# A change to a kernel

A Trainium2 kernel in raw Bass. Each change is traced through the code before it is run; then its result is given, and at the end why.

## The inputs

From the reference program:

~~~python
kernel_name = 'mk_xattn_ffn_d2_seqx_r8_640e4c'
~~~

The reference program's inputs, by name, type and shape:

~~~text
x: float32 [2, 256, 512]
ctx_4096: float32 [2, 512, 512]
mask_1x1xSxS2_ff0: float32 [1, 1, 256, 512]
L0_xattn_x1_scale: float32 [1]
L0_xattn_x1_zp: float32 [1]
L0_xattn_x2_scale: float32 [1]
L0_xattn_x2_zp: float32 [1]
L0_ffn_w_gate: float32 [1376, 512]
L0_ffn_w_up: float32 [1376, 512]
L0_ffn_w_down: float32 [512, 1376]
L1_xattn_q_proj_w: float32 [4096, 512]
L1_xattn_k_proj_w: float32 [1024, 512]
L1_xattn_v_proj_w: float32 [1024, 512]
L1_xattn_o_proj_w: float32 [512, 4096]
L1_xattn_q_norm_w: float32 [128]
L1_xattn_k_norm_w: float32 [128]
L1_ffn_router_w: float32 [512, 16]
L1_ffn_router_b: float32 [16]
L1_ffn_router_bias: float32 [16]
L1_ffn_ew1: float32 [16, 512, 128]
L1_ffn_eb1: float32 [16, 128]
L1_ffn_ew2: float32 [16, 512, 128]
L1_ffn_eb2: float32 [16, 128]
L1_ffn_ew3: float32 [16, 128, 512]
L1_ffn_eb3: float32 [16, 512]
L1_ffn_sw1: float32 [512, 256]
L1_ffn_sb1: float32 [256]
L1_ffn_sw2: float32 [512, 256]
L1_ffn_sb2: float32 [256]
L1_ffn_sw3: float32 [256, 512]
L1_ffn_sb3: float32 [512]
~~~

## The kernel

This version passes the check below. Parts that the changes do not touch are left out, as marked.

~~~python
import concourse.bass as bass
from concourse import mybir
from contextlib import ExitStack
F32 = mybir.dt.float32
F16 = mybir.dt.float16
BF16 = mybir.dt.bfloat16
I32 = mybir.dt.int32
U16 = mybir.dt.uint16
ALU = mybir.AluOpType
ACT = mybir.ActivationFunctionType
AX = mybir.AxisListType
P = 128
B, SQ, D = 2, 256, 512
# ... lines 14 to 16 left out
KD = D // P
MT = KV // P
F = 1376
FT = (F + P - 1) // P
QB = 32
NCH = 3 * FT
H, HK, DH = 32, 8, 128
R = H // HK
NE, NS, INTER = 16, 2, 128
EX = NE + NS
# ... lines 27 to 31 left out
SW = 64.0
SXW = SX * SW
SINT = 2.0 ** -8
SP = 1024.0
RAW = 4
LATE = 5
KB = 4
KW = 4
WS = FT
ER = 3
SC = 6
class Chain:
    def __init__(self, eng, sem):
        self.eng, self.sem, self.n, self.k = eng, sem, 0, 0
    def mark(self, ins):
        ins.then_inc(self.sem, 1)
        self.n, self.k = self.n + 1, self.k + 1
        return self.n
    def link(self, ins):
        self.eng.wait_ge(self.sem, self.mark(ins))
    def wait(self, value):
        self.eng.wait_ge(self.sem, value)
    def loop(self, lo, hi, per, body):
        base, k = self.n, self.k
        with self.eng.Fori(lo, hi) as i:
            self.n = base + (i - lo) * per
            body(i)
            assert self.k - k == per, (self.k - k, per)
# ... lines 60 to 64 left out
def plain_loop(eng, lo, hi, body):
    with eng.Fori(lo, hi) as i:
        body(i)
# ... lines 68 to 72 left out
def block_kernel(nc, x, ctx, ctx_t, quant_par, ident_in, ffn_w, kv_w, mask, norm_w, wq, wo,
                 router_w, router_b, moe_w, moe_b, moe_b3, tri_in, out):
    es = ExitStack()
    with es:
        arena = es.enter_context(nc.sbuf_tensor("arena", [P, 204 * 256], F32))
        def carve(kib, shape, dtype=F32):
            n = 1
            for s in shape:
                n *= s
            words = n if dtype in (F32, I32) else n // 2
            start = int(kib * 256)
            v = arena[:, start:start + words]
            if dtype != F32:
                v = v.bitcast(dtype)
            if len(shape) == 2:
                v = v.rearrange("p (a b) -> p a b", a=shape[0])
            if len(shape) == 3:
                v = v.rearrange("p (a b c) -> p a b c", a=shape[0], b=shape[1])
            return v
# ... lines 92 to 96 left out
        vv = [carve(72, (MT, HK * DH), F16), carve(88, (MT, HK * DH), F16)]
        ctx_t_raw = carve(88, (KD, KV))
        ctx_raw = carve(150, (MT, D))
        q2 = carve(166, (MT, D), BF16)
        q1 = carve(174, (NT, D), BF16)
        q1t = carve(178, (KD, TOK), BF16)
        wf = [carve(104, (WS, D), F16), carve(115, (WS, D), F16)]
        kw_raw = carve(126, (KD, D))
        kw = [carve(134, (2, KD * D), F16), carve(142, (2, KD * D), F16)]
        up = carve(150, (FT, TOK))
        gate = carve(172, (FT, TOK))
        upq, gateq = carve(150, (FT, TOK), I32), carve(172, (FT, TOK), I32)
# ... lines 109 to 119 stand in the diff
        aq = [carve(134, (2, KD * D), F16), carve(142, (2, KD * D), F16)]
        ao = [carve(126, (2, R * D), F16), carve(194, (2, R * D), F16)]
        sc = carve(150, (R, SKV))
        ph = carve(8, (R, 2, D), F16)
        pt = [carve(108, (2 * KD, R * P), F16), carve(158, (2 * KD, R * P), F16)]
        sqa = carve(190, (1, D))
        qn = carve(192, (1, D))
        qt = [carve(116, (R, P), F16), carve(117, (R, P), F16)]
        ot = [carve(118, (R, P), F16), carve(119, (R, P), F16)]
        mk = carve(104, (2, SKV))
        me_raw = carve(172, (ER, 3 * D))
# ... lines 131 to 176 left out
        den = small("den", [R])
        rden = small("rden", [R])
        mb = small("mb", [2, EX])
        mbs = small("mbs", [2, EX])
        def one(v, i):
            return v[:, bass.ds(i, 1)].squeeze(1) if not isinstance(i, int) else v[:, i]
        def cols(v, a, n):
            return v[:, bass.ds(a, n)]
        ps = es.enter_context(nc.psum_tensor("ps", [P, 8, 512], F32))
        def bank(i):
# ... lines 187 to 192 stand in the diff
        def sem(name):
            assert name not in names
            names.add(name)
            return es.enter_context(nc.semaphore(name))
        in_x, in_par, in_ctx, in_ctt = sem("in_x"), sem("in_par"), sem("in_ctx"), sem("in_ctt")
        in_raw, in_kw, in_mask, in_aq, in_ao = sem("in_raw"), sem("in_kw"), sem("in_mask"), sem("in_aq"), sem("in_ao")
        in_me, in_mp, stored = sem("in_me"), sem("in_mp"), sem("stored")
        own_v, own_a, own_g = sem("own_v"), sem("own_a"), sem("own_g")
        const_g, const_v = sem("const_g"), sem("const_v")
        var_ready, rstd_ready = sem("var_ready"), sem("rstd_ready")
# ... lines 203 to 208 left out
        xn_ready, xt_ps, xt_hi, xt_lo = sem("xn_ready"), sem("xt_ps"), sem("xt_hi"), sem("xt_lo")
        ct_sc, ct_hi, ct_lo, kw_sc, kw_hi, kw_lo = sem("ct_sc"), sem("ct_hi"), sem("ct_lo"), sem("kw_sc"), sem("kw_hi"), sem("kw_lo")
        k_ps, k_sq, k_ms, k_rs, k_nm, k_hi, k_lo = (sem("k_ps"), sem("k_sq"), sem("k_ms"), sem("k_rs"),
                                                    sem("k_nm"), sem("k_hi"), sem("k_lo"))
        k_tr = [sem("k_tr0"), sem("k_tr1")]
        v_ps, v_cp, v_lo = sem("v_ps"), sem("v_cp"), sem("v_lo")
        w_inv, w_div, w_mag, w_rnd, w_deq, w_t, w_hi, w_lo = (sem("w_inv"), sem("w_div"), sem("w_mag"), sem("w_rnd"), sem("w_deq"),
                                                       sem("w_t"), sem("w_hi"), sem("w_lo"))
        f_ps, f_cp = sem("f_ps"), sem("f_cp")
# ... lines 218 to 237 left out
        def _(sp):
# ... lines 239 to 245 left out
            def ring(n):
                if not isinstance(n, int) or n >= 1:
                    sp_wait(in_raw, n * 16)
                if not isinstance(n, int) or n >= RAW:
                    sp_wait(w_deq, n - RAW + 1)
                sp.dma_start(one(raw, n % RAW), one(ffn_w, n)).then_inc(in_raw, 16)
            def kw_load(c):
                if c >= 1:
                    sp.wait_ge(kw_lo, KD * c)
                sp.dma_start(kw_raw, kv_w[(c + 2) % KW]).then_inc(in_kw, 16)
# ... lines 256 to 260 left out
            plain_loop(sp, RAW, FT + 5, ring)
            kw_load(3)
            plain_loop(sp, FT + 5, NCH, ring)
# ... lines 264 to 270 left out
            sp.wait_ge(k_ps, 2 * MT)
# ... lines 272 to 282 left out
            def load_q(g):
                sp_wait(aw_lo, g * 8 - 4)
                src = wq[g] if isinstance(g, int) else wq[bass.ds(g, 1)].squeeze(0)
                sp.dma_start(aq_raw[:, 0], src).then_inc(in_aq, 16)
            def load_o(g):
                sp_wait(aw_lo, g * 8)
                src = wo[g] if isinstance(g, int) else wo[bass.ds(g, 1)].squeeze(0)
                sp.dma_start(ao_raw[:, 0], src).then_inc(in_ao, 16)
# ... lines 291 to 326 left out
            plain_loop(sp, 2, HK - 2, four_turns)
# ... lines 328 to 330 left out
            def expert_weights(e):
# ... lines 332 to 334 left out
                src = moe_w[w] if isinstance(w, int) else moe_w[bass.ds(w, 1)].squeeze(0)
                sp.dma_start(one(me_raw, e % ER), src).then_inc(in_me, 16)
            plain_loop(sp, ER, EX - 1, expert_weights)
# ... lines 338 to 343 left out
        def _(g):
# ... lines 345 to 352 left out
            def ct_low(k):
                g.wait_ge(ct_hi, k + 1)
                g.tensor_tensor(ct[1][:, k], ctx_t_raw[:, k], ct[0][:, k], ALU.subtract).then_inc(ct_lo, 1)
            def kw_scale(c, k):
                if k == 0:
                    g.wait_ge(in_kw, 16 * (c + 1))
                g.tensor_scalar(kw_raw[:, k], kw_raw[:, k], SW, 1.0, ALU.mult, ALU.mult).then_inc(kw_sc, 1)
            def kw_low(c, k):
                g.wait_ge(kw_hi, KD * c + k + 1)
                g.tensor_tensor(kw[1][:, c % 2, k * D:(k + 1) * D], kw_raw[:, k], kw[0][:, c % 2, k * D:(k + 1) * D],
                                ALU.subtract).then_inc(kw_lo, 1)
            def kw_split(c):
                for k in range(KD):
                    kw_scale(c, k)
                for k in range(KD):
                    kw_low(c, k)
            def divide(n):
                g.wait_ge(w_inv, n + 1)
                v = one(raw, n % RAW).rearrange("p (a b) -> p a b", b=QB)
                s = one(dsi, n % SC).unsqueeze(2).broadcast_to([P, D // QB, QB])
                g.tensor_tensor(v, v, s, ALU.mult).then_inc(w_div, 1)
            def scale_back(n):
# ... lines 375 to 383 stand in the diff
                    divide(n + 2)
# ... lines 385 to 391 stand in the diff
                if u >= 2:
                    g.wait_ge(k_nm, u - 1)
                g.tensor_tensor(rk[:, u % 2], ss[:, u % 2], nh[:, 0:R], ALU.pow).then_inc(k_rs, 1)
            def k_low(u):
                g.wait_ge(k_hi, u + 1)
                g.tensor_tensor(ks[:, u % 2, :, DH:2 * DH], quarters(kn0[:, 0]), ks[:, u % 2, :, 0:DH],
                                ALU.subtract).then_inc(k_lo, 1)
            ct_low(0)
            for k in range(KD):
                kw_scale(0, k)
            for k in range(1, KD):
                ct_low(k)
            for k in range(KD):
                kw_low(0, k)
            rstd(1)
            divide(0)
            divide(1)
            v_low(0)
            for k in range(KD):
                kw_scale(1, k)
            divide(2)
            v_low(1)
            kw_low(1, 0)
            kw_low(1, 1)
            v_low(2)
            kw_low(1, 2)
# ... lines 418 to 426 stand in the diff
                if k < KD - 1:
# ... lines 428 to 449 stand in the diff
                if i % 2 == 0 and u >= 0:
                    k_pow(u)
                    if u >= 1:
                        k_low(u - 1)
            for u in range(3, 2 * MT):
                k_pow(u)
                k_low(u - 1)
            k_low(2 * MT - 1)
            def attention_split(g_, part, half, between=None):
                pieces = []
                for k in (2 * half, 2 * half + 1):
                    src = (aq_raw, ao_raw)[part][:, 0, k * D:(k + 1) * D]
                    lo, hi = (cols(one(w, g_ % 2), k * D, D) for w in ((aq, ao)[part][1], (aq, ao)[part][0]))
                    pieces.append((k, src, lo, hi))
                    if k == 0:
                        wait_apart(g, (in_aq, in_ao)[part], (g_ + 1) * 16, (const_g, 2))
                    g.tensor_scalar(src, src, SW, 1.0, ALU.mult, ALU.mult).then_inc(aw_sc, 1)
                if between:
                    between()
                for k, src, lo, hi in pieces:
                    g.wait_ge(aw_hi, g_ * 8 + part * 4 + k + 1)
                    g.tensor_tensor(lo, src, hi, ALU.subtract).then_inc(aw_lo, 1)
# ... lines 472 to 499 left out
            with g.Fori(1, HK - 1) as j:
                for s in range(1, 5):
                    attention_step(j, s)
            def low_in(e, q):
                g.wait_ge(m_hi_in, e + 1)
                g.tensor_tensor(me[1][:, q, 0:2 * D], one(me_raw, e % ER)[:, 0:2 * D], me[0][:, q, 0:2 * D],
                                ALU.subtract).then_inc(m_lo_in, 1)
            def low_out(e, q):
                g.wait_ge(m_hi_out, e + 1)
                g.tensor_tensor(me[1][:, q, 2 * D:3 * D], one(me_raw, e % ER)[:, 2 * D:3 * D],
                                me[0][:, q, 2 * D:3 * D], ALU.subtract).then_inc(m_lo_out, 1)
# ... lines 511 to 521 left out
            plain_loop(g, 1, EX // 2, expert_turn)
            low_out(EX - 1, 1)
        @block.scalar
        def _(a):
            def copy(out_, in_, scale=1.0, bias=0.0):
                return a.activation(out_, in_, ACT.Copy, scale=scale, bias=bias)
# ... lines 528 to 533 left out
            for k in range(KD):
                copy(ctx_t_raw[:, k], ctx_t_raw[:, k], SX).then_inc(ct_sc, 1)
                a.wait_ge(ct_sc, k + 1)
                copy(ct[0][:, k], ctx_t_raw[:, k]).then_inc(ct_hi, 1)
            def kw_high(c, pieces=range(KD)):
                for k in pieces:
                    a.wait_ge(kw_sc, KD * c + k + 1)
                    if c >= 2:
                        a.wait_ge(v_ps, (c - 1) * MT)
                    copy(kw[0][:, c % 2, k * D:(k + 1) * D], kw_raw[:, k]).then_inc(kw_hi, 1)
            for k in range(KD):
                a.wait_ge(q1t_ps, k + 1)
                copy(q1t[:, k], bank(k).bitcast(BF16)[:, 0:TOK]).then_inc(q1t_ready, 1)
            kw_high(0)
# ... lines 548 to 551 left out
            def hidden_high(n, scale):
                for k in range(KD):
                    a.wait_ge(xt_ps, KD * n + k + 1)
                    copy(xt[0][:, k], hidden_bank(n, k), scale).then_inc(xt_hi, 1)
            def round_weights(n):
                w = one(raw, n % RAW)
                a.wait_ge(w_div, n + 1)
                copy(w, w, 1.0, MAGIC).then_inc(w_mag, 1)
                a.wait_ge(w_mag, n + 1)
                copy(w, w, 1.0, -MAGIC).then_inc(w_rnd, 1)
            def v_out(u):
                c, m = u // MT, u % MT
                src = bank(2 + u % 2 if u < MT else 4)
                a.wait_ge(v_ps, u + 1)
# ... lines 566 to 583 stand in the diff
                if u >= 2:
                    a.wait_ge(k_tr[u % 2], 16 * (u // 2))
                copy(ks[:, u % 2, :, 0:DH], quarters(kn0[:, 0])).then_inc(k_hi, 1)
            v_out(0)
            round_weights(0)
            v_out(1)
            round_weights(1)
            kw_high(1, [0, 1])
            v_out(2)
            kw_high(1, [2, 3])
            round_weights(2)
            for u in range(3, MT - 1):
                v_out(u)
            hidden_high(0, 1.0)
            v_out(MT - 1)
            v_out(MT)
            def weight_high(n):
# ... lines 601 to 607 stand in the diff
            def tile_turn(n, dst):
                weight_high(n + 1)
                round_weights(n + 3)
                tile_out(n, dst)
            weight_high(0)
            for n in range(FT):
                tile_turn(n, up)
                if n >= 4 and n % 2 == 0:
                    v_out(MT + n // 2 - 1)
# ... lines 617 to 635 stand in the diff
                gate_sigmoid(i)
                if i < FT - 1:
                    weight_high(2 * FT + i + 1)
                if i < FT - 3:
                    round_weights(2 * FT + i + 3)
                u = i // 2
                if i % 2 and u < 5:
# ... lines 643 to 652 stand in the diff
                copy(cols(one((aq, ao)[part][0], g_ % 2), k * D, D),
                     (aq_raw, ao_raw)[part][:, 0, k * D:(k + 1) * D]).then_inc(aw_hi, 1)
            def out_high(i):
                a.wait_ge(o_int, i + 1)
                copy(one(og[0], i), one(gateq, i), SINT).then_inc(o_hi, 1)
            plain_loop(a, 0, FT, out_high)
            for k in range(4):
                attention_high(0, 0, k)
            for i in range(2):
                a.wait_ge(k_tr[i], 16 * MT)
            def tile_high(t):
                a.wait_ge(h_ps, t + 1)
                copy(xt[0][:, :, t * P:(t + 1) * P], quarters(bank(6 + t % 2)), SX).then_inc(h_hi, 1)
            def q_square(u):
                a.wait_ge(a_q, u + 1)
                a.activation(sqa[:, 0], bank(4), ACT.Square).then_inc(a_sq, 1)
            def q_high(u):
                a.wait_ge(a_qt, u + 1)
                copy(qt[0], quarters(bank(5)), nws[:, 0:1]).then_inc(a_qh, 1)
            def o_high(u):
                a.wait_ge(a_o, u + 1)
                copy(ot[0], quarters(bank(6)), 1.0 / SP).then_inc(a_oh, 1)
            def p_high(u, h):
# ... lines 676 to 678 left out
                copy(ph[:, h, 0], sc[:, h]).then_inc(a_ph, 1)
# ... lines 680 to 711 left out
            with a.Fori(1, HK - 1) as j:
                for s in range(1, 5):
                    attention_step(j, s)
            def scale(e):
                wait_apart(a, in_me, (e + 1) * 16, (in_ctt, 16))
                copy(one(me_raw, e % ER), one(me_raw, e % ER), SW).then_inc(m_sc, 1)
            def high_in(e, q):
# ... lines 719 to 721 left out
                copy(me[0][:, q, 0:2 * D], one(me_raw, e % ER)[:, 0:2 * D]).then_inc(m_hi_in, 1)
            def high_out(e, q):
# ... lines 724 to 726 left out
                copy(me[0][:, q, 2 * D:3 * D], one(me_raw, e % ER)[:, 2 * D:3 * D]).then_inc(m_hi_out, 1)
# ... lines 728 to 744 left out
            for t in range(NT):
                a.wait_ge(xe_ps, t + 1)
                copy(xt[0][:, :, t * P:(t + 1) * P], quarters(bank(t)), SX).then_inc(xe_hi, 1)
            a.wait_ge(r_sub, 1)
            a.activation(lg, lg, ACT.Exp).then_inc(r_exp, 1)
            def gates_out():
                a.wait_ge(g_t, 1)
                copy(gt[0:NE + 1, 0], bank(1)[0:NE + 1, :]).then_inc(g_c, 1)
            def expert_step(j, s):
# ... lines 754 to 763 left out
                copy(ht[0][:, q], hv[:, q], 2.0 ** -16).then_inc(m_hh, 1)
# ... lines 765 to 772 left out
            with a.Fori(2, EX // 2 - 1) as j:
# ... lines 774 to 778 left out
        def _(pe):
# ... lines 780 to 785 left out
            for k in range(KD):
                for t in range(NT):
                    mm = pe.transpose(bank(k).bitcast(BF16)[:, t * P:(t + 1) * P], q1[:, t, k * P:(k + 1) * P],
                                      identb[:, :])
                mm.then_inc(q1t_ps, 1)
            pe.wait_ge(const_g, 2)
            for b in range(B):
                pe.wait_ge(q2_ready, b + 1)
                for k in range(KD):
                    mm = pe.matmul(bank(6 + b), ones[:, :], q2[:, b * KD + k], start=k == 0, stop=k == KD - 1)
                mm.then_inc(col_ps, 1)
            pe.wait_ge(q1t_ready, KD)
            for t in range(NT):
                for k in range(KD):
                    mm = pe.matmul(bank(2)[:, t:t + 1], q1t[:, k, t * P:(t + 1) * P], ones[:, 0:1],
                                   start=k == 0, stop=k == KD - 1)
            mm.then_inc(row_ps, 1)
            for t in range(NT):
                for k in range(KD):
                    mm = pe.matmul(bank((4, 5, 0, 1)[t]), q1t[:, k, t * P:(t + 1) * P], q2[:, t // 2 * KD + k],
                                   start=k == 0, stop=k == KD - 1)
                mm.then_inc(x1_ps, 1)
# ... lines 808 to 812 left out
            def hidden_transposes(n):
                pe.wait_ge(xn_ready, n + 1)
                for k in range(KD):
                    for t in range(NT):
                        mm = pe.transpose(hidden_bank(n, k)[:, t * P:(t + 1) * P], xn[:, t, k * P:(k + 1) * P], ident[:, :])
                    mm.then_inc(xt_ps, 1)
            def kv_product(c, m, dst):
                for k in range(KD):
                    lhs = [cols(h[:, k], m * P, P) for h in ct]
                    rhs = [cols(one(h, c), k * D, D) for h in kw]
                    mm = product(dst, lhs, rhs, k == 0, k == KD - 1)
                return mm
            def v_unit(u):
                c, m = u // MT, u % MT
                pe.wait_ge(kw_lo, KD * (c + 1))
                if u >= MT:
                    pe.wait_ge(v_cp, u)
                elif u >= 2:
                    pe.wait_ge(v_cp, u - 1)
                kv_product(c, m, bank(2 + u % 2 if u < MT else 4)).then_inc(v_ps, 1)
            def k_unit(u):
                c, m = u // MT, u % MT
# ... lines 835 to 841 stand in the diff
                v_unit(u)
            spread(0)
            for u in range(4, MT - 1):
                v_unit(u)
            hidden_transposes(0)
            v_unit(MT - 1)
            pe.wait_ge(xt_lo, 1)
# ... lines 849 to 858 stand in the diff
                n = base + i
                pe.wait_ge(w_lo, n + 1)
                if not isinstance(n, int) or n >= 2:
                    pe.wait_ge(f_cp, n - 1)
                for k in range(KD):
                    lhs = [cols(one(h, i), k * P, P) for h in wf]
                    mm = product(bank(odd), lhs, [h[:, k] for h in xt], k == 0, k == KD - 1)
                mm.then_inc(f_ps, 1)
            def step(base, i, odd):
                weight_transposes(base + i + 1)
                tile(base, i, odd)
            pe.wait_ge(xt_lo, KD)
            pe.wait_ge(v_cp, MT)
            weight_transposes(0)
            for i in range(3):
                step(0, i, i % 2)
            for j in range(1, FT // 2):
# ... lines 876 to 893 stand in the diff
                if u < 4:
                    weight_transposes(2 * FT + 3 + 2 * u)
            k_unit(5)
            spread(3)
            for u in range(6, 2 * MT):
                k_unit(u)
            spread(4)
            def down(i, t, first=False, last=False):
                lhs = [cols(one(h, i), t * P, P) for h in og]
                return product(bank(t), lhs, [one(h, i) for h in wf], first, last)
# ... lines 904 to 907 left out
            def down_tile(t):
                for i in range(FT - LATE, FT):
                    pe.wait_ge(o_lo, i + 1)
                    mm = down(i, t, last=i == FT - 1)
                mm.then_inc(d_ps, 1)
            def tile_transposes(t):
                pe.wait_ge(h_nm, t + 1)
                if t >= 2:
                    pe.wait_ge(h_lo, t - 1)
                for k in range(KD):
# ... lines 918 to 926 stand in the diff
            down_tile(2)
            tile_transposes(1)
            def q_unit(j, s):
                u, par_ = 4 * j + s, (j + s // 4) % 2
                if s % 4 == 0:
                    pe.wait_ge(aw_lo, (j + s // 4) * 8 + 4)
                if not isinstance(j, int) or u >= 1:
                    pe.wait_ge(a_qn, u)
                t = s % 4
                if isinstance(j, int) and u < NT:
                    pe.wait_ge(h_lo, u + 1)
                for k in range(KD):
                    rhs = [cols(one(h, par_), k * D, D) for h in aq]
                    mm = product(bank(4), [h[:, k, t * P:(t + 1) * P] for h in xt], rhs, k == 0, k == KD - 1)
                mm.then_inc(a_q, 1)
            def q_transposes(u):
# ... lines 943 to 945 left out
                for h in range(R):
                    mm = pe.transpose(bank(5)[:, h * P:(h + 1) * P], qn[:, 0, h * P:(h + 1) * P], ident[:, :])
                mm.then_inc(a_qt, 1)
            def scores(j, s):
# ... lines 950 to 954 left out
                for h in range(R):
# ... lines 956 to 959 left out
                    rhs = [cols(one(kt, 2 * (grp) + i), b * SKV, SKV) for i in range(2)]
                    product(bank(h), [w[:, h] for w in qt], rhs, True, True).then_inc(a_s, 1)
            def values(j, s):
# ... lines 963 to 969 left out
                for k in range(KD):
                    lhs = [cols(w[:, b * KD + k], grp * DH, DH) for w in vv]
                    rhs = [pt[s % 2][:, i * KD + k] for i in range(2)]
                    mm = product(bank(6), lhs, rhs, k == 0, k == KD - 1)
                mm.then_inc(a_o, 1)
            def project(j, s):
# ... lines 976 to 981 left out
                for h in range(R):
                    rhs = [cols(one(w, par_), h * D, D) for w in ao]
                    mm = product(bank(7), [w[:, h] for w in ot], rhs, h == 0, h == R - 1)
                mm.then_inc(a_y, 1)
# ... lines 986 to 1005 left out
            with pe.Fori(1, HK - 1) as j:
# ... lines 1007 to 1010 left out
            def expert_transposes(t):
                pe.wait_ge(xe_ready, t + 1)
                for k in range(KD):
                    mm = pe.transpose(bank(t)[:, k * P:(k + 1) * P], xn[:, t, k * P:(k + 1) * P], ident[:, :])
                mm.then_inc(xe_ps, 1)
            def hidden(e, q, pieces=((0, TOK),)):
# ... lines 1017 to 1019 left out
                for lo, hi in pieces:
                    for i in range(2):
                        if not isinstance(e, int) and i == 1:
                            pe.wait_ge(g_c, 1)
                        for k in range(KD):
                            lhs = [w[:, q, i * D + k * P:i * D + (k + 1) * P] for w in me]
                            mm = product(bank(2 * q + i)[:, lo:hi], lhs, [h[:, k, lo:hi] for h in xt], k == 0, k == KD - 1)
                        if hi == TOK:
                            mm.then_inc(m_h, 1)
# ... lines 1029 to 1056 left out
            for t in range(NT):
                for k in range(KD):
                    for i in range(2):
                        for w in range(2):
                            mm = pe.matmul(bank(7)[:, t * NE:(t + 1) * NE], xt[i][:, k, t * P:(t + 1) * P], rw[w][:, k],
                                           start=k + i + w == 0, stop=k == KD - 1 and i + w == 2)
            mm.then_inc(r_ps, 1)
# ... lines 1064 to 1071 left out
            for t in range(NT):
                mm = pe.transpose(bank(1)[0:NE + 1, t * P:(t + 1) * P], gts[:, t, 1:EX], ident[:, :])
            mm.then_inc(g_t, 1)
            with pe.Fori(1, EX // 2 - 1) as j:
# ... lines 1076 to 1080 left out
        def _(v):
# ... lines 1082 to 1086 left out
            def stt(out_, x_, s_, y_, o1, o2):
                return v.scalar_tensor_tensor(out_, x_, s_, y_, o1, o2)
# ... lines 1089 to 1094 left out
            ts(nws[:, 0:1], nws[:, 0:1], SW / DH ** 0.5, ALU.mult).then_inc(const_v, 1)
# ... lines 1096 to 1105 left out
            def block_maxima(n):
                v.wait_ge(in_raw, 16 * (n + 1))
                src = one(raw, n % RAW).rearrange("p (a b) -> p a b", b=QB)
                return own.mark(v.tensor_reduce(one(dsc, n % SC), src, AX.X, ALU.max, apply_absolute_value=True))
            def scales(n, maxima):
                own.wait(maxima)
                s = one(dsc, n % SC)
                return own.mark(ts(s, s, 1.0 / 7.0, ALU.mult, TINY, ALU.max))
            def inverse_scales(n, scaled):
                own.wait(scaled)
                v.reciprocal(one(dsi, n % SC), one(dsc, n % SC)).then_inc(w_inv, 1)
            def block_scales(n):
# ... lines 1118 to 1124 stand in the diff
            own.wait(own.n)
            for t in range(NT):
                own.mark(v.bn_aggr(mv[:, t], st6[:, t]))
            own.wait(own.n)
            norm_var()
            v.wait_ge(rstd_ready, 1)
            own.link(ts(rq[:, :], rs[:, :], inv1, ALU.mult))
            for t in range(NT):
                own.mark(ts(xn[:, t], xres[:, t], mv[:, t, 0:1], ALU.subtract, rq[:, t:t + 1], ALU.mult))
            own.wait(own.n)
            own.link(ts(flat(xn), flat(xn), par[:, 2:3], ALU.add, MAGIC, ALU.add))
            own.link(ts(flat(xn), flat(xn), MAGIC, ALU.max, MAGIC + 255.0, ALU.min))
            ts(flat(q1), flat(xn), MAGIC + 128.0, ALU.subtract).then_inc(q1_ready, 1)
# ... lines 1138 to 1142 left out
            for b in range(B):
                half = flat(ctx_raw[:, b * KD:(b + 1) * KD])
                ts(flat(q2[:, b * KD:(b + 1) * KD]), half, MAGIC + 255.0, ALU.min, MAGIC + 128.0, ALU.subtract)\
                    .then_inc(q2_ready, 1)
            for t in range(NT):
                v.wait_ge(col_ps, t // 2 + 1)
                stt(xres[:, t], bank(6 + t // 2), c1, xres[:, t], ALU.mult, ALU.add).then_inc(col_added, 1)
# ... lines 1150 to 1152 left out
            for t in range(NT):
                v.wait_ge(row_added, t + 1)
                v.wait_ge(x1_ps, t + 1)
                own.link(stt(xres[:, t], bank((4, 5, 0, 1)[t]), s12, xres[:, t], ALU.mult, ALU.add))
# ... lines 1157 to 1161 left out
            def normalise(k):
                v.wait_ge(rstd_ready, k + 1)
                for t in range(NT):
                    i = ts(xn[:, t], xres[:, t], mv[:, t, 0:1], ALU.subtract, rs[:, t:t + 1], ALU.mult)
# ... lines 1166 to 1171 left out
            def extrema(src, col):
                own.mark(v.tensor_reduce(mm2[:, 0, bass.ds(col, 1)], src, AX.X, ALU.max))
                own.mark(v.tensor_reduce(mm2[:, 1, bass.ds(col, 1)], src, AX.X, ALU.min, negate=True))
# ... lines 1175 to 1177 left out
            def parameters(k, n, factor):
# ... lines 1179 to 1191 left out
                own.link(ts(z, z, MAGIC + QMAX, ALU.min, MAGIC, ALU.subtract))
# ... lines 1193 to 1197 left out
                v.wait_ge(par_ready, k + 1)
            def clip(dst, k):
                return ts(dst, dst, aqp[:, k, 1:2], ALU.max, aqp[:, k, 2:3], ALU.min)
            parameters(0, NT, 1.0)
            own.link(ts(flat(xn), flat(xn), aqp[:, 0, 0:1], ALU.mult, MAGIC, ALU.add))
            own.link(clip(flat(xn), 0))
            ts(flat(xn), flat(xn), MAGIC, ALU.subtract, SINT, ALU.mult).then_inc(xn_ready, 1)
            def hidden_low(n, scale):
                for k in range(KD):
                    v.wait_ge(xt_hi, KD * n + k + 1)
                    stt(xt[1][:, k], hidden_bank(n, k), scale, xt[0][:, k], ALU.mult, ALU.subtract).then_inc(xt_lo, 1)
# ... lines 1209 to 1214 stand in the diff
            def weights(n, between=None):
                m = block_maxima(n + 3)
                weight_low(n)
                m = scales(n + 3, m)
                if between:
                    between()
                inverse_scales(n + 3, m)
            def integer(dst, src, k):
                return ts(dst, src, aqp[:, k, 0:1], ALU.mult, aqp[:, k, 2:3], ALU.min)
            def with_tiles(base, after, per):
                def turn(i):
                    weights(base + i, lambda: after(i - 2))
                weights(base + 1)
                own.loop(2, FT, 2 + per, turn)
                weights(base + FT)
# ... lines 1230 to 1232 left out
            def up_after(i):
                v.wait_ge(f_cp, i + 1)
                extrema(one(up, i), i)
            def gate_after(i):
                v.wait_ge(f_cp, FT + i + 1)
                extrema(one(gate, i), i)
                integer(one(upq, i), one(up, i), 1).then_inc(u_q, 1)
            weights(0)
# ... lines 1241 to 1256 left out
            weights(2 * FT + 1)
            for i in range(2, FT):
                gate_front(i)
                gated(i - 2)
                if i + 3 >= FT:
                    weight_low(2 * FT + i)
                    least(i - 2, gs_done)
                else:
                    weights(2 * FT + i, lambda: least(i - 2, gs_done))
                if i % 2 and i >= 3:
                    k_mean(i // 2 - 1)
# ... lines 1268 to 1274 stand in the diff
            def product_int(i):
                integer(gateq[:, i], gate[:, i], 3).then_inc(p_int, 1)
            def times_up(i):
                v.wait_ge(p_int, i + 1)
                v.wait_ge(u_q, i + 1)
                v.tensor_tensor_reduce(gate[:, i], gateq[:, i], upq[:, i], 1.0, -3.0e38, ALU.mult, ALU.max,
                                       mm2[:, 0, i:i + 1]).then_inc(p_done, 1)
# ... lines 1282 to 1291 stand in the diff
                integer(gateq[:, i], gate[:, i], 4).then_inc(o_int, 1)
            def out_low(i):
                v.wait_ge(o_hi, i + 1)
                stt(og[1][:, i], gateq[:, i], SINT, og[0][:, i], ALU.mult, ALU.subtract).then_inc(o_lo, 1)
            out_int(0)
            for i in range(FT):
# ... lines 1298 to 1303 stand in the diff
                v.wait_ge(h_out, t + 1)
                own.link(v.bn_stats(st6[:, t], xres[:, t]))
                own.link(v.bn_aggr(mv[:, t], st6[:, t]))
                ts(ve[:, t:t + 1], mv[:, t, 1:2], EPS, ALU.add).then_inc(h_var, 1)
            def tile_norm(t):
                v.wait_ge(h_rs, t + 1)
                ts(xn[:, t], xres[:, t], mv[:, t, 0:1], ALU.subtract, rs[:, t:t + 1], ALU.mult).then_inc(h_nm, 1)
            def tile_low(t):
                v.wait_ge(h_hi, t + 1)
                piece = [w[:, :, t * P:(t + 1) * P] for w in xt]
                stt(piece[1], quarters(bank(6 + t % 2)), SX, piece[0], ALU.mult, ALU.subtract).then_inc(h_lo, 1)
# ... lines 1315 to 1322 left out
            def q_mean(u):
                v.wait_ge(a_sq, u + 1)
                own.link(v.tensor_reduce(ss[:, 0], quarters(sqa[:, 0]), AX.X, ALU.add))
                ts(ss[:, 0], ss[:, 0], 1.0 / DH, ALU.mult, EPS * SXW * SXW, ALU.add).then_inc(a_ms, 1)
            def q_norm(u):
# ... lines 1328 to 1330 left out
                tt(quarters(qn[:, 0]), quarters(bank(4)), rk[:, 0].unsqueeze(2).broadcast_to([P, R, DH]),
                   ALU.mult).then_inc(a_qn, 1)
            def q_low(u):
                v.wait_ge(a_qh, u + 1)
                stt(qt[1], quarters(bank(5)), nws[:, 0:1], qt[0], ALU.mult, ALU.subtract).then_inc(a_ql, 1)
            def o_low(u):
                v.wait_ge(a_oh, u + 1)
                stt(ot[1], quarters(bank(6)), 1.0 / SP, ot[0], ALU.mult, ALU.subtract).then_inc(a_ol, 1)
            def add_out(j, s):
                t = s % 4
                v.wait_ge(a_y, 4 * j + s + 1)
                stt(xres[:, t], bank(7), 1.0 / SXW, xres[:, t], ALU.mult, ALU.add).then_inc(a_x, 1)
# ... lines 1343 to 1349 left out
            def p_low(u, h):
                v.wait_ge(a_ph, 4 * u + h + 1)
                tt(ph[:, h, 1], sc[:, h], ph[:, h, 0], ALU.subtract).then_inc(a_pl, 1)
# ... lines 1353 to 1397 left out
            own.link(ts(flat(rw_raw), flat(rw_raw), SW, ALU.mult))
            v.tensor_copy(flat(rw[0]), flat(rw_raw)).then_inc(r_ws, 1)
            v.wait_ge(r_ws, 1)
            tt(flat(rw[1]), flat(rw_raw), flat(rw[0]), ALU.subtract).then_inc(r_ws, 1)
# ... lines 1402 to 1413 left out
            def expert_norm(k, lo, hi):
                v.wait_ge(rstd_ready, k + 1)
                for t in range(lo, hi):
                    ts(xn[:, t], xres[:, t], mv[:, t, 0:1], ALU.subtract, rs[:, t:t + 1], ALU.mult).then_inc(xe_ready, 1)
            def expert_low(t):
                v.wait_ge(xe_hi, t + 1)
                piece = [w[:, :, t * P:(t + 1) * P] for w in xt]
                stt(piece[1], quarters(bank(t)), SX, piece[0], ALU.mult, ALU.subtract).then_inc(xe_lo, 1)
# ... lines 1422 to 1440 left out
            def expert_hidden(j, s):
                e, q = 2 * j + s, s % 2
                v.wait_ge(m_sg, e + 1)
                stt(hu[:, q], bank(2 * q), mbs[:, 0, bass.ds(expert_at(e), 1)], sg[:, q], ALU.add, ALU.mult).then_inc(m_u, 1)
                v.wait_ge(m_u, e + 1)
                v.wait_ge(m_h, 2 * e + 2)
                stt(hv[:, q], bank(2 * q + 1), mbs[:, 1, bass.ds(expert_at(e), 1)], hu[:, q], ALU.add, ALU.mult)\
                    .then_inc(m_v, 1)
            def expert_step(j, s, hidden_done=False):
# ... lines 1450 to 1453 left out
                stt(ht[1][:, q], hv[:, q], 2.0 ** -16, ht[0][:, q], ALU.mult, ALU.subtract).then_inc(m_hl, 1)
# ... lines 1455 to 1458 left out
            own.link(stt(lg, bank(7)[:, 0:NT * NE].rearrange("p (a b) -> p a b", a=NT), 1.0 / SXW, rb, ALU.mult, ALU.add))
            own.link(v.tensor_reduce(lmax, lg, AX.X, ALU.max))
            tt(lg, lg, over(lmax, NE), ALU.subtract).then_inc(r_sub, 1)
# ... lines 1462 to 1467 left out
            def ranks(dst, src, n):
                ra, rb_ = (w[:, :, 0:n * n].rearrange("p t (a b) -> p t a b", a=n) for w in (rt_a, rt_b))
                mine = src.unsqueeze(3).broadcast_to([P, NT, n, n])
                other = src.unsqueeze(2).broadcast_to([P, NT, n, n])
# ... lines 1472 to 1487 left out
            def expert_add(j, s):
                e = 2 * j + s
                for t in range(NT):
                    v.wait_ge(m_y, e * NT + t + 1)
                    stt(xres[:, t], bank(4 + t), gsc[:, t, bass.ds(expert_at(e), 1)], xres[:, t], ALU.mult, ALU.add)\
                        .then_inc(m_x, 1)
            expert_step(0, 0, True)
            def best(src, dst):
                own.link(v.tensor_reduce(top, src, AX.X, ALU.max))
                own.link(tt(dst, src, over(top, NE), ALU.is_equal))
# ... lines 1498 to 1501 left out
            own.link(stt(masked, rank, -4.0e30, masked, ALU.mult, ALU.add))
# ... lines 1503 to 1511 left out
            with v.Fori(1, EX // 2 - 1) as j:
# ... lines 1513 to 1518 left out
def kernel(**inputs):
# ... lines 1520 to 1544 left out
    wq = get["L1_xattn_q_proj_w"].T.reshape(KD, P, HK, R * DH).transpose(2, 1, 0, 3).reshape(HK, P, KD * D)
# ... lines 1546 to 1571 left out
~~~

## The check

Each version is built for the chip and then run in the instruction-level simulator with its race detector on. The run must end, and the outputs must be finite and agree with the reference within bounds. A version can fail by a data race, a semaphore race, a deadlock, NaN or inf, wrong values, a read of memory that it has not written, or a refusal by the build. The simulator fills memory that was never written with NaN and refuses most reads of bytes that still belong to an earlier tile.

## Change 1, to the kernel above

~~~diff
--- before.py
+++ after.py
@@ -109,11 +109,11 @@
         s16 = carve(10, (2, TOK), U16)
         og = [carve(150, (FT, TOK), F16), carve(161, (FT, TOK), F16)]
         raw = carve(194, (RAW, D))
-        deq = carve(202, (1, D))
+        deq = [carve(202, (D,)), carve(8, (D,))]
         sq0 = carve(16, (2, D))
         ks = carve(20, (2, R, 2 * DH), F16)
-        kn0 = carve(8, (1, D))
-        vf = carve(182, (2, D))
+        kn0 = carve(126, (1, D))
+        vf = [carve(182, (2, D)), carve(12, (2, D))]
         sig = carve(12, (2, TOK))
         aq_raw = carve(24, (1, KD * D))
         ao_raw = carve(32, (1, R * D))
@@ -187,6 +187,8 @@
             return one(ps, i)
         def hidden_bank(n, k):
             return bank(k + (KB if n == 0 else 0))
+        def key_bank(u):
+            return bank((0, 4, 5, 6)[u % KB])
         def quarters(v):
             return v.rearrange("p (a b) -> p a b", a=4)
         names = set()
@@ -375,9 +377,9 @@
                 g.wait_ge(w_rnd, n + 1)
                 v = one(raw, n % RAW).rearrange("p (a b) -> p a b", b=QB)
                 s = one(dsc, n % SC).unsqueeze(2).broadcast_to([P, D // QB, QB])
-                if not isinstance(n, int) or n >= 1:
-                    g.wait_ge(w_t, n)
-                g.tensor_tensor(deq[:, 0].rearrange("p (a b) -> p a b", b=QB), v, s, ALU.mult).then_inc(w_deq, 1)
+                if n >= 2:
+                    g.wait_ge(w_t, n - 1)
+                g.tensor_tensor(deq[n % 2].rearrange("p (a b) -> p a b", b=QB), v, s, ALU.mult).then_inc(w_deq, 1)
             def weights(n):
                 scale_back(n)
                 if n + 2 < NCH:
@@ -385,7 +387,7 @@
             def v_low(u):
                 g.wait_ge(v_cp, u + 1)
                 c, m = u // MT, u % MT
-                g.tensor_tensor(cols(vv[1][:, m], c * D, D), vf[:, u % 2], cols(vv[0][:, m], c * D, D),
+                g.tensor_tensor(cols(vv[1][:, m], c * D, D), vf[c][:, u % 2], cols(vv[0][:, m], c * D, D),
                                 ALU.subtract).then_inc(v_lo, 1)
             def k_pow(u):
                 g.wait_ge(k_ms, u + 1)
@@ -418,9 +420,13 @@
             kw_low(1, 3)
             v_low(3)
             scale_back(0)
-            for u in range(4, MT + 1):
+            for u in range(4, MT - 1):
                 v_low(u)
-            weights(1)
+            g.wait_ge(xt_ps, KD)
+            scale_back(1)
+            for u in range(MT - 1, MT + 1):
+                v_low(u)
+            divide(3)
             weights(2)
             for k in range(KD):
                 kw_scale(2, k)
@@ -428,22 +434,22 @@
                     weights(3 + k)
             for j in range(1, 5):
                 weights(2 * j + 4)
-                v_low(MT + j)
                 kw_low(2, j - 1)
                 weights(2 * j + 5)
-            for u in range(MT + 5, 2 * MT):
-                v_low(u)
-                weights(u + 1)
+                v_low(MT + j)
+            for j in range(3):
+                weights(2 * j + 14)
+                weights(2 * j + 15)
+                v_low(MT + 5 + j)
             for k in range(KD):
-                weights(2 * MT + 1 + k)
+                if k < 3:
+                    weights(20 + k)
                 kw_scale(3, k)
-            for k in range(2):
-                weights(2 * MT + 5 + k)
-                kw_low(3, 2 * k)
-                kw_low(3, 2 * k + 1)
-            assert 2 * MT + 7 == 2 * FT + 1
+            assert 20 + 3 == 2 * FT + 1
             weights(2 * FT + 1)
             weights(2 * FT + 2)
+            for k in range(KD):
+                kw_low(3, k)
             for i in range(2, FT - 1):
                 weights(2 * FT + 1 + i)
                 u = i // 2 - 2
@@ -566,18 +572,20 @@
                 copy(cols(vv[0][:, m], c * D, D), src, 1.0 / SW)
                 if u >= 2:
                     a.wait_ge(v_lo, u - 1)
-                copy(vf[:, u % 2], src, 1.0 / SW).then_inc(v_cp, 1)
+                copy(vf[c][:, u % 2], src, 1.0 / SW).then_inc(v_cp, 1)
             def k_square(u):
                 a.wait_ge(k_ps, u + 1)
                 if u >= 2:
                     a.wait_ge(k_ms, u - 1)
-                a.activation(sq0[:, u % 2], bank(3 + u % KB), ACT.Square).then_inc(k_sq, 1)
+                a.activation(sq0[:, u % 2], key_bank(u), ACT.Square).then_inc(k_sq, 1)
             def k_high(u):
                 a.wait_ge(k_rs, u + 1)
                 if u >= 1:
                     a.wait_ge(k_lo, u)
+                else:
+                    a.wait_ge(kw_lo, KD * KW)
                 for h in range(R):
-                    ins = copy(kn0[:, 0, h * DH:(h + 1) * DH], bank(3 + u % KB)[:, h * DH:(h + 1) * DH],
+                    ins = copy(kn0[:, 0, h * DH:(h + 1) * DH], key_bank(u)[:, h * DH:(h + 1) * DH],
                                rk[:, u % 2, h:h + 1])
                 ins.then_inc(k_nm, 1)
                 a.wait_ge(k_nm, u + 1)
@@ -601,7 +609,7 @@
                 a.wait_ge(w_t, n + 1)
                 if n >= WS:
                     a.wait_ge(f_ps, n - WS + 1)
-                copy(wf[0][:, n % WS], bank(2), SW).then_inc(w_hi, 1)
+                copy(wf[0][:, n % WS], bank(2 + n % 2), SW).then_inc(w_hi, 1)
             def tile_out(n, dst):
                 a.wait_ge(f_ps, n + 1)
                 copy(dst[:, n % FT], bank(n % 2), aqp[:, 0, 4:5]).then_inc(f_cp, 1)
@@ -617,19 +625,18 @@
                 if 3 <= n < 3 + KD:
                     kw_high(2, [n - 3])
             for n in range(FT, 2 * FT):
-                if n == FT + 4:
-                    a.wait_ge(v_lo, 2 * MT)
                 tile_turn(n, gate)
-                if n < FT + 3:
-                    v_out(MT + 5 + n - FT)
-                if FT + 6 <= n < FT + 6 + KD:
-                    kw_high(3, [n - FT - 6])
+                if n in (FT + 1, FT + 3, FT + 5):
+                    v_out(MT + 5 + (n - FT) // 2)
+                if n >= 2 * FT - KD:
+                    kw_high(3, [n - 2 * FT + KD])
             def gate_sigmoid(i):
                 a.wait_ge(g_dq, i + 1)
                 a.activation(sig[:, i % 2], gateq[:, i], ACT.Sigmoid, scale=aqp[:, 2, 3:4]).then_inc(own_a, 1)
                 a.wait_ge(own_a, i + 1)
                 copy(s16[:, i % 2], sig[:, i % 2], 65536.0).then_inc(s_y, 1)
             a.wait_ge(par_ready, 3)
+            a.wait_ge(v_lo, 2 * MT)
             for i in range(FT):
                 if i >= 2:
                     a.wait_ge(gs_done, i - 1)
@@ -643,10 +650,11 @@
                     k_square(u)
                 elif i % 2 == 0 and u >= 2:
                     k_high(u - 2)
-            for u in range(5, 2 * MT):
-                k_square(u)
-                k_high(u - 1)
-            k_high(2 * MT - 1)
+            k_square(5)
+            for u in range(4, 2 * MT):
+                if u + 2 < 2 * MT:
+                    k_square(u + 2)
+                k_high(u)
             def attention_high(g_, part, k):
                 n = g_ * 8 + part * 4 + k
                 a.wait_ge(aw_sc, n + 1)
@@ -835,7 +843,7 @@
                 pe.wait_ge(kw_lo, KD * (KW // 2 + c + 1))
                 if u >= KB:
                     pe.wait_ge(k_nm, u - KB + 1)
-                kv_product(c, m, bank(3 + u % KB)).then_inc(k_ps, 1)
+                kv_product(c, m, key_bank(u)).then_inc(k_ps, 1)
             pe.wait_ge(ct_lo, KD)
             pe.wait_ge(row_terms, 1)
             for u in range(4):
@@ -849,10 +857,10 @@
             v_unit(MT)
             def weight_transposes(n):
                 pe.wait_ge(w_deq, n + 1)
-                if not isinstance(n, int) or n >= 1:
-                    pe.wait_ge(w_lo, n)
+                if n >= 2:
+                    pe.wait_ge(w_lo, n - 1)
                 for k in range(4):
-                    mm = pe.transpose(bank(2)[:, k * P:(k + 1) * P], deq[:, 0, k * P:(k + 1) * P],
+                    mm = pe.transpose(bank(2 + n % 2)[:, k * P:(k + 1) * P], deq[n % 2][:, k * P:(k + 1) * P],
                                       ident[:, :])
                 mm.then_inc(w_t, 1)
             def tile(base, i, odd):
@@ -876,18 +884,15 @@
                 for i in (2 * j + 1, 2 * j + 2):
                     step(0, i, i % 2)
                 v_unit(MT + j)
-            step(FT, 0, FT % 2)
             spread(1)
-            v_unit(MT + 5)
-            for i in range(1, 3):
+            for i in range(FT):
                 step(FT, i, (FT + i) % 2)
-                v_unit(MT + 5 + i)
-            with pe.Fori(1, FT // 2) as j:
-                for s in range(2):
-                    step(FT, 2 * j + 1 + s, (FT + 1 + s) % 2)
+                if i in (1, 3, 5):
+                    v_unit(MT + 5 + i // 2)
             weight_transposes(2 * FT + 1)
             spread(2)
             pe.wait_ge(v_cp, 2 * MT)
+            pe.wait_ge(f_cp, 2 * FT)
             for u in range(5):
                 weight_transposes(2 * FT + 2 + 2 * u)
                 k_unit(u)
@@ -918,9 +923,10 @@
                     mm = pe.transpose(bank(6 + t % 2)[:, k * P:(k + 1) * P], xn[:, t, k * P:(k + 1) * P], ident[:, :])
                 mm.then_inc(h_ps, 1)
             pe.wait_ge(w_lo, NCH)
-            pe.wait_ge(k_nm, 2 * MT)
+            pe.wait_ge(k_nm, 2 * MT - 3)
             down_chunk(0, first=True)
             plain_loop(pe, 1, FT - LATE, down_chunk)
+            pe.wait_ge(k_nm, 2 * MT)
             down_tile(0)
             down_tile(1)
             tile_transposes(0)
@@ -1118,7 +1124,7 @@
                 inverse_scales(n, scales(n, block_maxima(n)))
             def weight_low(n):
                 v.wait_ge(w_hi, n + 1)
-                stt(one(wf[1], n % WS), bank(2), SW, one(wf[0], n % WS), ALU.mult, ALU.subtract).then_inc(w_lo, 1)
+                stt(one(wf[1], n % WS), bank(2 + n % 2), SW, one(wf[0], n % WS), ALU.mult, ALU.subtract).then_inc(w_lo, 1)
             v.wait_ge(in_x, 16)
             for t in range(NT):
                 own.mark(v.bn_stats(st6[:, t], xres[:, t]))
@@ -1209,6 +1215,8 @@
             hidden_low(0, 1.0)
             def k_mean(u):
                 v.wait_ge(k_sq, u + 1)
+                if u >= 2:
+                    v.wait_ge(k_rs, u - 1)
                 ms = one(ss, u % 2)
                 own.link(v.tensor_reduce(ms, quarters(one(sq0, u % 2)), AX.X, ALU.add))
                 ts(ms, ms, 1.0 / (DH * SX * SX), ALU.mult, EPS * SW * SW, ALU.add).then_inc(k_ms, 1)
@@ -1268,7 +1276,6 @@
             for i in (FT - 2, FT - 1):
                 gated(i)
                 least(i, gs_done)
-            k_mean(4)
             own.wait(own.n)
             parameters(3, FT, aqp[:, 2, 7:8])
             own.link(tt(aqp[:, 3, 7:8], aqp[:, 3, 3:4], aqp[:, 1, 3:4], ALU.mult))
@@ -1282,10 +1289,10 @@
             product_int(0)
             for i in range(FT):
                 times_up(i)
+                k_mean(4 + i)
                 if i + 1 < FT:
                     product_int(i + 1)
                 least(i, p_done)
-                k_mean(5 + i)
             own.wait(own.n)
             parameters(4, FT, aqp[:, 3, 7:8])
             def out_int(i):
@@ -1298,6 +1305,8 @@
                 if i + 1 < FT:
                     out_int(i + 1)
                 out_low(i)
+                if i == 0:
+                    k_mean(2 * MT - 1)
             def tile_sum(t):
                 v.wait_ge(d_ps, t + 1)
                 stt(xres[:, t], bank(t), aqp[:, 4, 4:5], xres[:, t], ALU.mult, ALU.add).then_inc(h_out, 1)
~~~

### Trace

1. The hunks, in order (FT=11, NCH=33, KD=4, and the removed assert gives MT=8):
- Carves: `deq` becomes two slots at 202 and 8 KiB. `kn0` moves from 8 to 126. `vf` becomes two buffers at 182 and 12.
- `key_bank`: K products use PSUM banks 0, 4, 5, 6 instead of 3 to 6.
- `scale_back`: `deq[n % 2]`, waits `w_t >= n-1`.
- `v_low` uses `vf[c]`.
- GpSimd order: new `xt_ps` wait, `scale_back(1)` and `divide(3)` split, `v_low`/`kw_low` moved.
- ACT: `vf[c]`, `key_bank`, a `kw_lo` wait in `k_high(0)`, `bank(2 + n % 2)`, a moved `v_lo` wait and moved `v_out`/`kw_high`. `k_square` now runs two ahead of `k_high`.
- PE: transposes alternate banks 2/3, `spread(1)` is earlier, the Fori is unrolled, an `f_cp` wait is added, and the `k_nm` wait is split.
- Vector: `bank(2 + n % 2)`, a `k_rs` wait in `k_mean`, `k_mean(4)` moved, and `k_mean(15)` moved into the output loop.

2. Is `deq` safe with two slots? `scale_back(n)` overwrites the slot read by transpose n-2, and `w_t >= n-1` covers exactly that read. n=2 waits 1, n=17 waits 16, n=32 waits 31. Every printed call of `scale_back` and `weight_transposes` passes a Python int, so `deq[n % 2]` indexes a list legally. The earlier tenant of 8..10 KiB is in lines 92 to 96, left out. The new `g.wait_ge(xt_ps, KD)` before `scale_back(1)` waits for all the transposes of `xn`, which fits `xn` living there.

3. Are transpose banks 2 and 3 safe? `weight_transposes(0)` follows `pe.wait_ge(v_cp, MT)`, so the V reads of banks 2 and 3 are over. Transpose n then waits `w_lo >= n-1`. `weight_low(n-2)` itself waited `w_hi >= n-1`, so both readers are done. On Vector, n is symbolic inside `own.loop`, but `bank` is `one(ps, i)`, and `one` takes an expression through `bass.ds`. This closes.

4. `vf`: `vf[1]` spans 12..16 KiB, shared with `sig`. The first `sig` write follows `a.wait_ge(v_lo, 2 * MT)`. Slot reuse within V is held by `v_lo >= u-1`. `vf[0]` at 182 lies in gate tile 5, and `v_out(9)` waited `v_lo >= 8`, so every c=0 read precedes that tile's output. This closes.

5. `kn0` at 126..128 overlays `kw_raw`. `k_high(0)` waits `kw_lo >= 16`, so all four residual passes have read it, and the load for c=3 preceded the last of them. Later `k_high(u)` waits `k_lo >= u`. This closes.

6. K banks: `pe.wait_ge(f_cp, 2 * FT)` frees bank 0 and `v_cp >= 16` frees bank 4. Reuse waits `k_nm >= u-3`. `down_chunk` uses banks 0 to 3. The last K unit in bank 0 is u=12, and `k_nm >= 13` covers it. Banks 4 to 6 hold u=13 to 15, and `k_nm >= 16` precedes `tile_transposes`. The bank used by `spread` is left out.

7. Reordered weight turns. GpSimd runs weights 2..13, then 14/15 `v_low(13)`, 16/17 `v_low(14)`, 18/19 `v_low(15)`, then 20 to 24 and 25 to 32: none is missing. ACT emits `v_out(13)`, `v_out(14)`, `v_out(15)` after tiles 12, 14, 16, and PE emits those products after the same tiles. `kw_high(3, [0..3])` falls after turns 18..21. For turn 20, `round_weights(23)` needs `divide(23)` from weights(21), which needs `w_inv` 24 from Vector weights(20), which needs `w_hi` 21 from turn 19. This is acyclic. For the earlier `spread(1)`, Vector's weights(11) needs `w_hi` 12, fed by the transpose in step(0,10), before `spread(1)`. The place of `parameters(1)` is left out.

8. K pipeline, first trips. ACT does `k_square` 0..4 at i=1,3,5,7,9 and `k_high` 0..3 at i=4,6,8,10. Vector does `k_mean` 0..3 at i=3,5,7,9. Then come `k_square(5)`, `k_square(6)`, `k_high(4)` and so on. Could `ss` be overwritten early, now that squares run ahead? `k_mean(u)` waits `k_rs >= u-1`, so `k_pow(u-2)` has read it. `sq0` is held by `k_ms >= u-1`. `rk` is held by `k_nm >= u-1`.

9. Middle trip. `k_square(6)` needs `k_ps` 7 and `k_ms` 5. `k_mean(4)` runs at i=0 of the product loop, after `parameters(3)`. PE reaches `spread(3)` after `k_unit(5)`, which needs only `k_nm` 2. In the product loop `k_mean(4 + i)` covers 4..14. `k_mean(14)` needs `k_sq` 15, issued by ACT before `k_high(12)`. All of this advances. `spread(4)` follows `k_unit(15)`, which needs `k_nm` 12, so `parameters(4)` can also finish.

10. Last trip. After `parameters(4)` Vector runs `out_int(0)`, then for i=0 `out_int(1)`, `out_low(0)`, and only then `k_mean(15)`. `out_low(0)` begins with `v.wait_ge(o_hi, i + 1)`, so it needs `o_hi` 1. Can ACT supply it? `o_hi` is incremented by `out_high`, run from `plain_loop(a, 0, FT, out_high)`. In ACT's program that loop stands after `for u in range(4, 2 * MT): ... k_high(u)`, whose last call is `k_high(15)`.

11. `k_high(15)` begins with `a.wait_ge(k_rs, u + 1)`, so 16. The sixteenth `k_rs` comes from GpSimd `k_pow(15)`, which begins with `g.wait_ge(k_ms, u + 1)`, again 16. `k_ms` is incremented once per `k_mean`. Vector has made calls 0..14, so it stands at 15, and the sixteenth is the call queued behind `out_low(0)`.

12. The cycle in full: Vector `out_low(0)` waits `o_hi` 1; ACT `out_high(0)` sits behind `k_high(15)`; `k_high(15)` waits `k_rs` 16; GpSimd `k_pow(15)` waits `k_ms` 16; Vector `k_mean(15)` sits behind `out_low(0)`. The Trainium skill's architecture overview gives each engine its own instruction stream, synchronised only through semaphores, so no engine can step past its blocked wait. Before the change, `k_mean(5 + i)` reached 15 at i=10 of the product loop, ahead of any `o_hi` wait, and ACT could finish `k_high(15)`.

13. PE is stopped too. It can pass `k_nm >= 13` but blocks in `down_chunk`, at the latest at `k_nm >= 16`. Nothing outside the cycle increments these semaphores in the printed lines.

14. Weighing: the buffer and bank changes close on printed waits, apart from the left-out lines named in steps 2, 6 and 7. The cycle of step 12 does not depend on timing and is met on every schedule, before any output is stored. The forecast is a deadlock at the move of `k_mean(2 * MT - 1)` behind `out_low(0)`.

Verdict before the run: it deadlocks (chance of passing: 2 in 100).

### Result

The version deadlocked.

~~~text
DeadlockException: Deadlock detected!
simulate(): machine quiescent with 30 timeline(s) still parked — deadlock:
  core 0 I-163: parked on SemWait { wait: SyncWait { sync_type: semaphore, id: 152, ant_name: Some("k_lo"), wait_mode: sem_ge_imm, wait_value: Some(15), wait_reg: None }, receive_overhead_ns: 0 }
  core 0 I-1974: parked on SemWait { wait: SyncWait { sync_type: semaphore, id: 149, ant_name: Some("k_rs"), wait_mode: sem_ge_imm, wait_value: Some(16), wait_reg: None }, receive_overhead_ns: 4 }
  core 0 I-3776: parked on SemWait { wait: SyncWait { sync_type: semaphore, id: 176, ant_name: Some("o_lo"), wait_mode: sem_ge_imm, wait_value: Some(1), wait_reg: None }, receive_overhead_ns: 29 }
  core 0 I-6412: parked on SemWait { wait: SyncWait { sync_type: semaphore, id: 175, ant_name: Some("o_hi"), wait_mode: sem_ge_imm, wait_value: Some(1), wait_reg: None }, receive_overhead_ns: 7 }
~~~

## Trying a fix

Step 12 of the trace already found this cycle. In the message, `o_hi` 1 is Vector's `out_low(0)`, `k_rs` 16 is ACT's `k_high(15)`, and `o_lo` 1 is PE's first `down_chunk`. Only four of the 30 parked lines are printed, so GpSimd's `k_ms` 16 is not seen. The repair must put `k_mean(2 * MT - 1)` ahead of `out_low(0)`.

~~~diff
--- before.py
+++ after.py
@@ -1305,7 +1305,7 @@
                 if i + 1 < FT:
                     out_int(i + 1)
-                out_low(i)
                 if i == 0:
                     k_mean(2 * MT - 1)
+                out_low(i)
             def tile_sum(t):
                 v.wait_ge(d_ps, t + 1)
~~~

`k_mean(15)` now needs only `k_sq` 16 and `k_rs` 14. ACT issues `k_square(15)` before `k_high(13)`, and `k_pow(13)` needs only `k_ms` 14, so both arrive without `o_hi`. Then `k_pow(15)`, `k_high(15)` and `out_high(0)` can run. The number of `k_mean` calls stays 16. The remaining risk is a race in the moved buffers or banks that the deadlock hid, chiefly against left-out lines; the printed waits cover the reuse, so it weighs little. Chance of passing: 88 in 100.

The patched version passed the check.

The passing run confirms that the deadlock is gone; the patched version was not run on a chip. The patch cures the cycle. `out_low(0)` now follows `k_mean(15)`, which stays in the output loop.
- "must" is too strong: ACT could run `out_high(0)` before `k_high(15)`, by reading.
- "needs only `k_ms` 14" is false: `k_pow(13)` also waits `k_nm` 12, from `k_high(11)`.
- `down_chunk` as the waiter on `o_lo` guesses at left-out lines.

## Why change 1 failed

The rule comes from the code plus the Trainium skill's overview: each engine has its own instruction stream and is synchronised only by semaphores, so a queued increment cannot pass a blocked wait.

Before the change, every `k_mean` call stood ahead of `parameters(4)`, and so ahead of Vector's first wait on `o_hi`.

A chip would hang too: the debugging page lists an unsatisfiable set of semaphore waits as a cause of kernel hangs.

The trace in hindsight. The forecast was right. Steps 10 to 12 decided it, and the message and the patched run bear them out.

Step 4 is false in "`vf[0]` at 182 lies in gate tile 5". `vf[0]` is (2, D) in F32, 4 KiB, so it spans 182 to 186, and gate tiles are 2 KiB from 172: it covers tiles 5 and 6. The conclusion holds, since `v_out(9)` waited `v_lo >= 8` on ACT before either tile's output.

Steps 2, 6 and 7 leaned on left-out lines for the tenant of 8 KiB, the bank of `spread` and the place of `parameters(1)`. The patched version keeps those lines and passes, which settles them for the simulator.

To carry over. When a call whose increment other engines wait for is moved past a wait, follow every trip, the first and the last included, through every engine's program order, and check that the increment which that wait needs is not queued, directly or through other engines, behind a wait for the moved call.
